# A change to a kernel

A Trainium2 kernel in raw Bass. Each change is traced through the code before it is run; then its result is given, and at the end why.

## The inputs

From the reference program:

~~~python
kernel_name = 'mk_metaformer_d1_conv_nhwc768_r4_23c597'
~~~

The reference program's inputs, by name, type and shape:

~~~text
x: float32 [2, 48, 48, 192]
L0_conv_registers: float32 [16, 192]
L0_conv_qkv_w: float32 [576, 192]
L0_conv_qkv_b: float32 [576]
L0_conv_out_w: float32 [192, 192]
L0_conv_out_b: float32 [192]
L0_ffn_gate_w: float32 [16, 192]
L0_ffn_w1: float32 [16, 512, 192]
L0_ffn_w2: float32 [16, 192, 512]
L0_ffn_w3: float32 [16, 512, 192]
L0_ffn_sw1: float32 [1024, 192]
L0_ffn_sw2: float32 [192, 1024]
L0_ffn_sw3: float32 [1024, 192]
~~~

## The kernel

This version passes the check below. Parts that the changes do not touch are left out, as marked.

~~~python
import itertools
import concourse.bass as bass
from concourse import mybir
from contextlib import ExitStack
def metaformer_block(nc, x, kv_reg_t, wqk, bqk, wv, bv, wo, bo, gate_t, w13a, w13b, w2, sw13, sw2,
                     ident, tri, mask_q, mask_k, token_ids, iota_e, iota_s, list_init, out):
    f32, bf16, i32 = mybir.dt.float32, mybir.dt.bfloat16, mybir.dt.int32
    ALU, ACT, AX = mybir.AluOpType, mybir.ActivationFunctionType, mybir.AxisListType
    ds = bass.ds
    D, SIDE, NB = 192, 48, 12
    BAND = 8 * SIDE
    T = NB * BAND
    NT = T // 128
    QR, QC, HALO = 8, 16, 3
    KR, MC, WC = QR + 2 * HALO, QC + 2 * HALO, 8 + 2 * HALO
    NREG, H, E = 16, 12, 16
    NWIN = KR * WC
    NKEY = NWIN + NREG
    CHUNK = (7 * WC, 7 * WC + NREG)
    NMASK = 330
    PADT = HALO * SIDE
    COL0 = [min(max(8 * j - HALO, 0), SIDE - WC) for j in range(6)]
    MASK0 = [min(max(QC * c - HALO, 0), SIDE - MC) for c in range(3)]
    EDGE = (0, 1, 5)
    EX, INTER = 16, 512
    SINTER = 1024
    SLOTS = 2 * T // 128 + EX
    V8, AHEAD = 8, 7
    USED = (2 * T - EX) // 128 + EX
    RING = 4
    XW = 256
    NBATCH = 3 * NT
    ctx = ExitStack()
    with ctx:
        def sem(name):
            return ctx.enter_context(nc.semaphore(name))
        def sems(name, n):
            return [sem(f"{name}{i}") for i in range(n)]
        v_dram = nc.dram_tensor("v_dram", (T + 2 * PADT, H * 32), f32).ap()
        xn_dram = nc.dram_tensor("xn_dram", (T + 128, XW), f32).ap()
        xt_dram = nc.dram_tensor("xt_dram", (D, T), f32).ap()
        acc_dram = nc.dram_tensor("acc_dram", (T + 128, D), f32).ap()
        list_dram = nc.dram_tensor("list_dram", (128 * SLOTS, 2), i32).ap()
        top = nc.sbuf_usable_end // 64 * 64 - 128
        cursor = [(nc.sbuf_base + 63) // 64 * 64]
        def place(name, shape, dt, at=None):
            size = 2 if dt == bf16 else 4
            for n in shape[1:]:
                size *= n
            size = (size + 31) // 32 * 32
            where = cursor[0] if at is None else at[0]
            t = nc.alloc_sbuf_tensor_at(name, shape, dt, offset=where)
            if at is None:
                cursor[0] += size
            else:
                at[0] += size
            return t
# ... lines 58 to 69 left out
        at = [arena]
        k_T = place("k_T", [128, 2, T + 2 * PADT], f32, at)
        q_T = place("q_T", [128, 3, T], f32, at)
        qk_end = at[0]
        k_reg = place("k_reg", [128, 2, NREG], f32, at)
        k_win = place("k_win", [128, 3, 2, 2, NKEY], f32, at)
        mask_ks = place("mask_ks", [128, 3, 3, NMASK], bf16, at)
        mask_qn = place("mask_qn", [128, 128], bf16, at)
        mask_qs = place("mask_qs", [128, 128], bf16, at)
        vst = place("vst", [128, 3, 2, 2, H * 32], f32, at)
        probs = place("probs", [128, 2, 4, NKEY], f32, at)
        probsT = place("probsT", [128, 2, 2, 512], f32, at)
        nmax = place("nmax", [128, 2, 4], f32, at)
        o_raw = place("o_raw", [128, H, 32], f32, at)
        o_rs = place("o_rs", [128, H], f32, at)
# ... lines 85 to 102 left out
        parity = place("parity", [128, 2], f32, at)
        q_scale = place("q_scale", [128, 2], f32, at)
# ... lines 105 to 110 left out
        a_xnT = place("a_xnT", [128, 2, 2, BAND], f32, at)
        a_v = place("a_v", [128, 2, 3, H * 32], f32, at)
        a_st = place("a_st", [128, 3, 6], f32, at)
        a_mv = place("a_mv", [128, 3, 2], f32, at)
        a_ve = place("a_ve", [128, 3], f32, at)
        a_rs = place("a_rs", [128, 3], f32, at)
        zeros = place("zeros", [128, 2 * H * 32], f32, at)
        reg_m = place("reg_m", [128, NREG], f32, at)
        reg_tl = place("reg_tl", [128, NREG], f32, at)
        reg_v = place("reg_v", [NREG, H * 32], f32, at)
        assert at[0] <= top, at[0]
        at = [arena]
        w13r = place("w13r", [128, RING, 3, INTER], f32, at)
# ... lines 124 to 132 left out
        at = [stage]
        w2_sb = place("w2_sb", [128, EX, 4, D], f32, at)
        after_w2 = at[0]
        at = [stage]
# ... lines 137 to 153 left out
        at = [after_w2]
        c_x2 = place("c_x2", [128, 3, D], f32, at)
        at = [max(b_end, at[0])]
# ... lines 157 to 161 left out
        ps = ctx.enter_context(nc.psum_tensor("ps", [128, 8, 512], f32))
# ... lines 163 to 165 left out
        s_attn = sem("s_attn")
        s_zero = sem("s_zero")
        s_ones = sem("s_ones")
        s_pad = sem("s_pad")
        s_kpad = sem("s_kpad")
        s_half = sem("s_half")
        s_tz = sem("s_tz")
        s_mq = sem("s_mq")
        s_wo = sem("s_wo")
        r_ps = sem("r_ps")
        r_k = sem("r_k")
        r_v = sem("r_v")
        r_vin = sem("r_vin")
        s_bq = sem("s_bq")
        a_xld = sems("a_xld", 3)
# ... lines 181 to 189 left out
        a_vev = sem("a_vev")
# ... lines 191 to 195 left out
        b_S = sem("b_S")
        b_kreg = sem("b_kreg")
        b_kwin = sem("b_kwin")
        b_nm = sem("b_nm")
        b_exp = sem("b_exp")
        b_T = sem("b_T")
# ... lines 202 to 254 left out
        d_sc = sem("d_sc")
        s_out = sem("s_out")
        passed_pool = sem("passed_pool")
        passed_dve = sem("passed_dve")
        pair_stage = place("pair_stage", [128, 2, 2, 2], i32, [top])
        idx_stage = place("idx_stage", [128, 2, 2], i32, [top + 64])
        WEIGHTS, BIASES, ATTN = 13, 15, 33
        def patch(dram, i, c, w):
            return dram[ds(i * BAND, BAND), :].rearrange("(r c) d -> r c d", c=SIDE)[
                :, QC * c:QC * (c + 1), 0:w]
        def turns(eng, n, body, last=None, apart=1):
            for j in range(apart):
                body(j)
            with eng.Fori(apart, n - 1 if last else n) as j:
                body(j)
            if last:
                last(n - 1)
        def head_of(b, r):
            return 2 * r + b if b < 2 else (8, 10, 9, 11)[r]
        def copies_by(batch):
            on_dve = batch + 1 - (batch + 3) // 3
            return on_dve, 2 * (batch + 1) - on_dve
        block = ctx.enter_context(nc.Block())
        @block.sync
        def _(sp):
            def load_band(n):
                if n >= 3:
                    sp.wait_ge(a_norm, n - 2)
                sp.dma_start(a_x[:, n % 3, :, :], x[n * BAND:(n + 1) * BAND, :].rearrange(
                    "(s p) d -> p s d", p=128)).then_inc(a_xld[n % 3], 16)
# ... lines 285 to 287 left out
            for rows, at0 in ((wqk[:, 0, :, :], 0), (wqk[0:32, 1, :, :], 96)):
                wide_w = rows.rearrange("p j x -> p (j x)")
                n = wide_w.shape[0]
                for g, lo, hi, to in ((0, 0, 128, 0), (1, 192, 320, 0), (2, 128, 192, 0), (2, 320, 384, 64)):
                    sp.dma_start(w_m[at0:at0 + n, g, to:to + hi - lo], wide_w[:, lo:hi]).then_inc(s_w, 16)
            wide_w = wqk[32:96, 1, :, :].rearrange("p j x -> p (j x)")
            for g, half, lo, hi, to in ((0, 0, 0, 128, 0), (1, 1, 192, 320, 0), (2, 0, 128, 192, 0),
                                        (2, 0, 320, 384, 64)):
                sp.dma_start(w_t[64 * half:64 * half + 64, g, to:to + hi - lo], wide_w[:, lo:hi]).then_inc(s_w, 16)
            sp.dma_start(bv_sb[:], bv).then_inc(s_w, 16)
            load_band(2)
            def store_v(n):
                sp.wait_ge(a_vev, 3 * n + 3)
                sp.dma_start(v_dram[PADT + n * BAND:PADT + (n + 1) * BAND, :].rearrange("(s p) d -> p s d", p=128),
                             a_v[:, n % 2, :, :]).then_inc(a_vst[n % 2], 16)
            for dst, src in ((bo_sb, bo), (gate_sb, gate_t), (tri_sb, tri.bitcast(bf16)), (ids_sb, token_ids),
                             (iotas_sb, iota_s)):
                sp.dma_start(dst[:], src).then_inc(s_attn, 16)
            load_band(3)
            for r in range(4):
                sp.dma_start(mask_qn[32 * r:32 * r + 24, :], mask_q.bitcast(bf16)).then_inc(s_attn, 16)
                for e, i in enumerate(EDGE):
                    sp.dma_start(mask_ks[32 * r:32 * r + 24, e, :, :].rearrange("p c x -> p (c x)"),
                                 mask_k[:, i * 3 * NMASK:(i + 1) * 3 * NMASK].bitcast(bf16)).then_inc(s_attn, 16)
            load_band(4)
            store_v(0)
            sp.wait_ge(s_wo, 1)
            for b in range(3):
                for r in range(4):
                    h = head_of(b, r)
                    sp.dma_start(wo_sb[32 * r + 16 * (b % 2):32 * r + 16 * (b % 2) + 16, b // 2, :],
                                 wo[32 * (h % 4):32 * (h % 4) + 16, h // 4, :]).then_inc(s_attn, 16)
            sp.dma_start(list_dram.rearrange("(p s) w -> p (s w)", p=128), list_init).then_inc(l_init, 16)
            sp.wait_ge(s_zero, 1)
# ... lines 322 to 327 left out
            for c in range(3):
                for p in range(2):
                    sp.dma_start(vst[7 * WC:7 * WC + NREG, c, p, 1, :], reg_v[:, :]).then_inc(r_vin, 16)
            def tile_in(m):
                i, c = m // 3, m % 3
# ... lines 333 to 348 left out
            def tile_out(m):
                i, c = m // 3, m % 3
                sp.wait_ge(b_x2, m + 1)
                sp.dma_start(patch(acc_dram, i, c, D), x2[:, c, :]).then_inc(b_x2st[c], 16)
                sp.wait_ge(b_xn2, 2 * m + 2)
                sp.dma_start(patch(xn_dram, i, c, XW), xn2[:, c, :]).then_inc(b_xn2st[c], 16)
                sp.wait_ge(b_xT, m + 1)
                sp.dma_start(xt_dram.rearrange("(k p) t -> p k t", k=2)[:, :, 128 * m:128 * (m + 1)],
                             xn2T[:, c, :, :]).then_inc(b_xTst[c], 16)
# ... lines 358 to 374 left out
            def load_x(n):
                tokens = ds(n * BAND, BAND)
                sp.dma_start(c_x[:, n % 2, 0, :], xt_dram[0:128, tokens]).then_inc(c_xld[n % 2], 16)
                for k in range(2):
                    sp.dma_start(c_x[64 * k:64 * (k + 1), n % 2, 1, :],
                                 xt_dram[128:192, tokens]).then_inc(c_xld[n % 2], 16)
            NW = 2 * (NB - EX // 2)
            def load_w13(j):
                if j >= RING:
                    sp.wait_ge(d_a, j - RING + 1)
                    sp.wait_ge(d_b, j - RING + 1)
                e = sp.value_load(slot_expert[0:1, j:j + 1], min_val=0, max_val=EX - 1)
                sp.dma_start(w13r[:, j % RING, 0:2, :], w13a[:, ds(e, 1), :, :].squeeze(1)).then_inc(d_up[j % RING], 16)
                sp.dma_start(w13r[:, j % RING, 2, :], w13b[:, ds(e, 1), :].squeeze(1)).then_inc(d_up[j % RING], 16)
            def load_x2(n):
                for s in range(3):
                    sp.dma_start(c_x2[:, s, :], patch(acc_dram, n, s, D)).then_inc(c_x2ld, 16)
# ... lines 392 to 430 left out
        def _(pool):
            nc.gpsimd.memset(minus_half[:], -0.5).then_inc(s_half, 1)
            pool.wait_ge(s_half, 1)
            def root_a(n):
                pool.wait_ge(a_var, n + 1)
                nc.gpsimd.tensor_tensor(a_rs[:, :], a_ve[:, :], minus_half[:, :], ALU.pow).then_inc(a_pow, 1)
            nc.gpsimd.memset(reg_v[:, :], 1.0).then_inc(s_ones, 1)
            nc.gpsimd.memset(a_v[:, :, :, :], 1.0).then_inc(s_ones, 1)
            nc.gpsimd.memset(zeros[:], 0.0).then_inc(s_zero, 1)
            nc.gpsimd.memset(wo_sb[:, :, :], 0.0).then_inc(s_wo, 1)
            nc.gpsimd.memset(o_n[:, :, :, :], 0.0).then_inc(s_wo, 1)
            for at0 in (0, PADT + T):
                nc.gpsimd.memset(k_T[:, :, at0:at0 + PADT], 0.0).then_inc(s_kpad, 1)
            for n in range(NB):
                root_a(n)
            def stage_tile(m):
                c = m % 3
                pool.wait_ge(b_xld[c], 16 * (m // 3) + 16)
                if m >= 3:
                    pool.wait_ge(b_x2, m - 2)
                nc.gpsimd.tensor_tensor(xb[:, c, :], x_p[:, c, :], bo_sb[:, :], ALU.add).then_inc(b_xb, 1)
            def root(m):
                pool.wait_ge(b_var, m + 1)
                nc.gpsimd.tensor_tensor(b_rs[:, :], b_ve[:, :], minus_half[:, 0:1], ALU.pow).then_inc(b_pow, 1)
            def normalize_o(m):
                pool.wait_ge(b_ors, m + 1)
                pool.wait_ge(b_oT, 2 * m)
                raw = o_raw[:, :, :].rearrange("p (b q) d -> p b q d", b=3)
                rs = o_rs[:, :].rearrange("p (b q) -> p b q", b=3)
                for b in range(3):
                    nc.gpsimd.tensor_tensor(o_n[:, b // 2, :, 16 * (b % 2):16 * (b % 2) + 16], raw[:, b, :, 0:16],
                                            rs[:, b, :].unsqueeze(2).broadcast_to([128, 4, 16]),
                                            ALU.mult).then_inc(b_on, 1)
            pool.wait_ge(s_attn, 16 * ATTN)
            def windows(m):
                i, c = m // 3, m % 3
                if m >= 3:
                    pool.wait_ge(b_S, 24 * (m - 2))
                for p in range(2):
                    c0 = COL0[2 * c + p]
                    for g in range(2):
                        rows = k_T[:, g, i * BAND:i * BAND + KR * SIDE].rearrange("p (r c) -> p r c", c=SIDE)
                        nc.gpsimd.tensor_copy(k_win[:, m % 3, p, g, 0:NWIN].rearrange("p (r c) -> p r c", c=WC),
                                              rows[:, :, c0:c0 + WC]).then_inc(b_kwin, 1)
            def row_norm(m):
                c = m % 3
                pool.wait_ge(b_pow, m + 1)
                if m >= 3:
                    pool.wait_ge(b_xn2st[c], 16 * (m // 3))
                    pool.wait_ge(b_xTps, m - 2)
                for lo, hi, at0 in ((0, D, 0), (128, D, D)):
                    nc.gpsimd.tensor_scalar(xn2[:, c, at0:at0 + hi - lo], x2[:, c, lo:hi], b_mv[:, 0:1],
                                            b_rs[:, 0:1], ALU.subtract, ALU.mult).then_inc(b_xn2, 1)
# ... lines 484 to 525 left out
            def gather(j):
                if j >= V8:
                    pool.wait_ge(d_xTps, j - V8 + 1)
                pool.sem_inc(passed_pool, 1)
                nc.gpsimd.indirect_dma_start(xg[:, j % V8, :], None, xn_dram, bass.IndirectOffsetOnAxis(
                    ap=lists[:, j, 0:1], axis=0)).then_inc(d_g[j % V8], 16)
            def add_rows(j):
                pool.wait_ge(d_y, j + 1)
                if j:
                    pool.wait_ge(d_sc, 16 * j)
                pool.sem_inc(passed_pool, 1)
                nc.gpsimd.indirect_dma_start(acc_dram, bass.IndirectOffsetOnAxis(
                    ap=lists[:, j, 0:1], axis=0), ys[:, j % V8, :], None,
                    compute_op=ALU.add).then_inc(d_sc, 16)
# ... lines 540 to 547 left out
        def _(act):
# ... lines 549 to 561 left out
            def xnT_out(n):
                act.wait_ge(a_xTps, n + 1)
                nc.scalar.copy(a_xnT[:, n % 2, :, :], ps[:, 0:2, 0:BAND]).then_inc(a_xnTev, 1)
            def q_out(n, k):
                return nc.scalar.activation(
                    q_T[:, k, n * BAND:(n + 1) * BAND].rearrange("p (c r x) -> p r c x", c=SIDE // 8, x=8),
                    ps[:, 2, 0:BAND].rearrange("p (r c x) -> p r c x", c=SIDE // 8, x=8), ACT.Identity,
                    bias=q_bias[:, 0, k:k + 1], scale=q_scale[:, k:k + 1])
            def last_heads(n):
                for k in range(2):
                    nc.scalar.activation(
                        q_T[64 * k:64 * k + 64, 2, n * BAND:(n + 1) * BAND].rearrange(
                            "p (c r x) -> p r c x", c=SIDE // 8, x=8),
                        ps[0:64, 4, 0:BAND].rearrange("p (r c x) -> p r c x", c=SIDE // 8, x=8), ACT.Identity,
                        bias=q_bias[0:64, 1, k:k + 1], scale=q_scale[0:64, k:k + 1])
                for k in range(2):
                    ins = nc.scalar.activation(k_T[64 * k:64 * k + 64, 1, PADT + n * BAND:PADT + (n + 1) * BAND],
                                               ps[64:128, 4, 0:BAND], ACT.Identity, bias=b_qk[64:128, 2:3])
                return ins
            xnT_out(0)
            act.wait_ge(s_bias, 16 * BIASES)
            act.wait_ge(s_bq, 1)
            for n in range(NB):
                if n + 1 < NB:
                    xnT_out(n + 1)
                act.wait_ge(a_gps, 3 * n + 1)
                q_out(n, 0)
                q_out(n, 1).then_inc(a_qev, 1)
                act.wait_ge(a_gps, 3 * n + 3)
                last_heads(n).then_inc(a_qev, 1)
                if 6 <= n < 10:
                    r = n - 6
                    act.wait_ge(s_attn, 16 * ATTN)
                    nc.scalar.copy(mask_qs[32 * r:32 * r + 24, :].rearrange("p (c r x) -> p r c x", c=2, x=8),
                                   mask_qn[32 * r:32 * r + 24, :].rearrange("p (r c x) -> p r c x", c=2, x=8)
                                   ).then_inc(s_mq, 1)
            def exps(batch):
                for r in range(4):
                    act.wait_ge(b_nm, 3 * batch + min(r, 2) + 1)
                    if batch >= 2:
                        act.wait_ge(b_T, 2 * batch - 2)
                    nc.scalar.activation(probs[:, batch % 2, r, :], ps[:, r, 0:NKEY], ACT.Exp,
                                         bias=nmax[:, batch % 2, r:r + 1]).then_inc(b_exp, 1)
            def probsT_out(batch, half):
                act.wait_ge(b_T, 2 * batch + half + 1)
                if batch >= 2:
                    act.wait_ge(b_V, 4 * batch - 4)
                nc.scalar.copy(probsT[0:CHUNK[1], batch % 2, half, :], ps[0:CHUNK[1], 4 + half, :]).then_inc(b_TcA, 1)
            def xn2T_out(m):
                act.wait_ge(b_xTps, m + 1)
                if m >= 3:
                    act.wait_ge(b_xTst[m % 3], 16 * (m // 3))
                nc.scalar.copy(xn2T[:, m % 3, :, :], ps[0:96, 7, 0:256]).then_inc(b_xT, 1)
            for turn in range(NBATCH + 3):
                if turn < NBATCH:
# ... lines 617 to 621 left out
                if turn % 3 == 2 and 0 <= turn // 3 - 3 < NT:
                    xn2T_out(turn // 3 - 3)
            def silus(lo, hi):
                for q in range(lo, hi):
                    act.wait_ge(c_a, q + 1)
                    if q >= 2:
                        act.wait_ge(c_h, q - 1)
                    nc.scalar.activation(s_sg[:, q % 2, :], ps[:, 2 * (q % 3), 0:BAND], ACT.Silu).then_inc(c_silu, 1)
            def xT_out(j):
                act.wait_ge(d_xTps, j + 1)
                if j >= 2:
                    act.wait_ge(d_a, j - 1)
                    act.wait_ge(d_b, j - 1)
                nc.scalar.copy(xa[:, j % 2, :], ps[:, 4 + j % 2, 0:XW]).then_inc(d_xTev, 1)
            def d_silus(j):
                act.wait_ge(d_a, j + 1)
                if j >= 2:
                    act.wait_ge(d_h, j - 1)
                nc.scalar.activation(m_sg[:, j % 2, :], ps[:, 2 * (j % 2), :], ACT.Silu).then_inc(d_silu, 1)
            silus(0, 4)
# ... lines 642 to 644 left out
            silus(6, 8)
            act.wait_ge(r_sub, 1)
            nc.scalar.activation(rt[1][:], rt[0][:], ACT.Exp).then_inc(r_exp, 1)
            silus(8, 8 * NB)
            xT_out(0)
# ... lines 650 to 654 left out
        def _(dve):
            steps = [0]
            def step(ins):
                ins.then_inc(dve_s, 1)
                steps[0] += 1
                dve.wait_ge(dve_s, steps[0])
            def scales():
                dve.wait_ge(s_ident, 16)
                dve.wait_ge(s_bias, 16 * BIASES)
                step(nc.vector.tensor_reduce(parity[:, :], ident_sb[:, :].rearrange("p (a b x) -> p b a x", a=4, b=2),
                                             AX.XY, ALU.add))
                step(nc.vector.tensor_scalar(q_scale[:, :], parity[:, :], 0.25, None, ALU.mult))
                nc.vector.tensor_scalar(q_bias[:, 0, :], q_scale[:, :], b_qk[:, 0:1], None, ALU.mult)
                nc.vector.tensor_scalar(q_bias[0:64, 1, :], q_scale[0:64, :], b_qk[0:64, 2:3], None,
                                        ALU.mult).then_inc(s_bq, 1)
            def stats(n):
                dve.wait_ge(a_xld[n % 3], 16 * (n // 3) + 16)
                for s in range(3):
                    ins = nc.vector.bn_stats(a_st[:, s, :], a_x[:, n % 3, s, :])
                step(ins)
                dve.sem_inc(passed_dve, 1)
                for s in range(3):
                    ins = nc.vector.bn_aggr(a_mv[:, s, :], a_st[:, s, :])
                step(ins)
                nc.vector.tensor_scalar(a_ve[:, :], a_mv[:, :, 1], 1e-6, None, ALU.add).then_inc(a_var, 1)
            def normalize(n):
                dve.wait_ge(a_pow, n + 1)
                if n >= 2:
                    dve.wait_ge(a_xTps, n - 1)
                for s in range(3):
                    for lo, hi, at0 in ((0, D, 0), (128, D, D)):
                        ins = nc.vector.tensor_scalar(a_xn[:, n % 2, s, at0:at0 + hi - lo], a_x[:, n % 3, s, lo:hi],
                                                      a_mv[:, s, 0:1], a_rs[:, s:s + 1], ALU.subtract, ALU.mult)
                ins.then_inc(a_norm, 1)
            def v_add(n, s):
                w = 3 * n + s
                dve.wait_ge(a_vps, w + 1)
                nc.vector.tensor_tensor(a_v[:, n % 2, s, :].rearrange("p (h x) -> p h x", x=32)[:, :, 0:16],
                                        ps[:, 5 + s, 0:D].rearrange("p (h d) -> p h d", d=16),
                                        bv_sb[:, :].rearrange("p (h d) -> p h d", d=16), ALU.add).then_inc(a_vev, 1)
            stats(0)
            normalize(0)
# ... lines 697 to 699 left out
            dve.wait_ge(r_ps, 2)
            dve.wait_ge(s_w, 16 * WEIGHTS)
            dve.wait_ge(s_ones, 2)
            nc.vector.tensor_scalar(k_reg[:, 0, :], ps[:, 6, 0:NREG], b_qk[:, 1:2], None, ALU.add)
# ... lines 704 to 707 left out
            nc.vector.tensor_tensor(reg_v[:, :].rearrange("p (h x) -> p h x", x=32)[:, :, 0:16],
                                    ps[0:NREG, 7, 0:D].rearrange("p (h d) -> p h d", d=16),
                                    bv_sb[0:NREG, :].rearrange("p (h d) -> p h d", d=16), ALU.add).then_inc(r_v, 1)
            for n in range(NB):
                if n + 2 < NB:
                    stats(n + 2)
                dve.wait_ge(a_gps, 3 * n + 2)
                nc.vector.tensor_scalar(k_T[:, 0, PADT + n * BAND:PADT + (n + 1) * BAND], ps[:, 3, 0:BAND],
                                        b_qk[:, 1:2], None, ALU.add).then_inc(a_kev, 1)
                if n >= 2:
                    dve.wait_ge(a_vst[n % 2], 16 * (n // 2))
                v_add(n, 0)
                v_add(n, 1)
                v_add(n, 2)
                if n + 2 < NB:
                    normalize(n + 2)
            dve.wait_ge(a_qev, 2 * NB)
            dve.wait_ge(a_vev, 3 * NB)
            nc.vector.memset(ps[:, 4:6, :], 0.0).then_inc(s_tz, 1)
            def maxima(batch):
                dve.wait_ge(b_S, 8 * batch + 8)
                if batch >= 2:
                    dve.wait_ge(b_exp, 4 * batch - 4)
                for lo, hi in ((0, 1), (1, 2), (2, 4)):
                    nc.vector.tensor_reduce(nmax[:, batch % 2, lo:hi], ps[:, lo:hi, 0:NKEY], AX.X, ALU.max,
                                            negate=True).then_inc(b_nm, 1)
            def probsT_out(batch):
                dve.wait_ge(b_T, 2 * batch + 1)
                if batch >= 2:
                    dve.wait_ge(b_V, 4 * batch - 4)
                nc.vector.tensor_copy(probsT[0:CHUNK[1], batch % 2, 0, :], ps[0:CHUNK[1], 4, :]).then_inc(b_TcD, 1)
            def o_turn(m):
                dve.wait_ge(b_V, 12 * m + 12)
                if m >= 3:
                    dve.wait_ge(b_gps, m - 2)
                if m:
                    dve.wait_ge(b_on, 3 * m)
                nc.vector.transpose(o_raw[:, :, :].rearrange("p h x -> p (h x)"), ps[:, 6, 0:3 * 128]).then_inc(b_oraw, 1)
            def o_sums(m):
                dve.wait_ge(b_oraw, m + 1)
                nc.vector.reciprocal(o_rs[:, :], o_raw[:, :, 16]).then_inc(b_ors, 1)
            def o_back(m):
                dve.wait_ge(b_on, 3 * m + 3)
                dve.wait_ge(b_Pps, m)
                for a in range(2):
                    nc.vector.transpose(oT[:, a, :].rearrange("p (r h x) -> p h r x", h=2, x=8),
                                        o_n[:, a, :, :].rearrange("p q x -> p (q x)").rearrange(
                                            "p (h r x) -> p h r x", h=2, x=8)).then_inc(b_oT, 1)
            def add_x(m):
                c = m % 3
                dve.wait_ge(b_Pps, m + 1)
                dve.wait_ge(b_xb, m + 1)
                if m >= 3:
                    dve.wait_ge(b_x2st[c], 16 * (m // 3))
                    dve.wait_ge(b_xn2, 2 * (m - 2))
                nc.vector.tensor_tensor(x2[:, c, :], ps[:, 7, 0:D], xb[:, c, :], ALU.add).then_inc(b_x2, 1)
            def row_stats(m):
                dve.wait_ge(b_x2, m + 1)
                if m:
                    dve.wait_ge(b_xn2, 2 * m)
                step(nc.vector.bn_stats(b_st[:, :], x2[:, m % 3, :]))
                dve.sem_inc(passed_dve, 1)
                step(nc.vector.bn_aggr(b_mv[:, :], b_st[:, :]))
                nc.vector.tensor_scalar(b_ve[:, :], b_mv[:, 1:2], 1e-5, None, ALU.add).then_inc(b_var, 1)
            def logits_out(m):
                dve.wait_ge(b_gps, m + 1)
                nc.vector.tensor_copy(logits[:, m, :], ps[:, 6, BAND:BAND + E]).then_inc(b_lg, 1)
            maxima(0)
            dve.wait_ge(s_wo, 2)
            for turn in range(NBATCH + 3):
                t, k = turn // 3, turn % 3
                if 1 <= turn <= NBATCH and k != 1:
                    probsT_out(turn - 1)
                if k == 0 and 0 <= t - 2 < NT:
# ... lines 782 to 795 left out
            def wide(a):
                return a[:, :].unsqueeze(2).broadcast_to([128, NT, E])
            def narrow(a):
                return a.unsqueeze(1).broadcast_to([128, NT, E])
            def by_tile(a):
                return a[:].rearrange("p e n -> p n e")
            def flat(a):
                return a[:].rearrange("p e n -> p (e n)")
# ... lines 804 to 859 left out
            def take(route, n):
                for ins in itertools.islice(route, n):
                    step(ins)
            def chunk(q):
                dve.wait_ge(c_silu, q + 1)
                dve.wait_ge(c_b, q + 1)
                v.tensor_tensor(s_h[:, q % 8, :], s_sg[:, q % 2, :], ps[:, 2 * (q % 3) + 1, 0:BAND],
                                ALU.mult).then_inc(c_h, 1)
            def add_z(n):
                for s in range(3):
                    w = 3 * n + s
                    dve.wait_ge(c_zps, w + 1)
                    dve.wait_ge(c_x2ld, 48 * n + 48)
                    v.tensor_tensor(c_x2[:, s, :], ps[:, 6 + w % 2, 0:D], c_x2[:, s, :], ALU.add).then_inc(c_z, 1)
            def band(n, route=(), pace=0):
                for m in range(8):
                    chunk(8 * n + m)
                    take(route, pace)
                take(route, 99)
                add_z(n)
# ... lines 880 to 899 left out
            def h_out(j):
                dve.wait_ge(d_silu, j + 1)
                dve.wait_ge(d_b, j + 1)
                if j >= 2:
                    dve.wait_ge(d_yps, j - 1)
                nc.vector.tensor_tensor(m_h[:, j % 2, :], m_sg[:, j % 2, :], ps[:, 2 * (j % 2) + 1, :],
                                        ALU.mult).then_inc(d_h, 1)
            def y_out(j):
                dve.wait_ge(d_yps, j + 1)
                if j >= V8:
                    dve.wait_ge(d_sc, 16 * (j - V8 + 1))
                nc.vector.tensor_scalar(ys[:, j % V8, :], ps[:, 6 + j % 2, 0:D], lists[:, j, 1:2].bitcast(f32), None,
                                        ALU.mult).then_inc(d_y, 1)
            for j in range(USED):
                h_out(j)
                if j:
                    y_out(j - 1)
            y_out(USED - 1)
        @block.tensor
        def _(pe):
            mm, tr = nc.tensor.matmul, nc.tensor.transpose
            lo, hi = slice(0, 64), slice(64, 128)
            def transpose_x(n):
                pe.wait_ge(a_norm, n + 1)
                pe.wait_ge(a_xnTev, n)
                for c in range(2):
                    for s in range(3):
                        ins = tr(ps[:, c, 128 * s:128 * (s + 1)], a_xn[:, n % 2, s, 128 * c:128 * (c + 1)],
                                 ident_sb[:, :])
                ins.then_inc(a_xTps, 1)
            def group_main(n, g):
                mm(ps[:, 2 + g, 0:BAND], w_m[:, g, :], a_xnT[:, n % 2, 0, :], start=True, stop=False)
            def group_tail(n, g, half):
                mm(ps[:, 2 + g, 0:BAND], w_t[half, g, :], a_xnT[half, n % 2, 1, :], start=False,
                   stop=True).then_inc(a_gps, 1)
            def v_main(n, s):
                mm(ps[:, 5 + s, 0:D], a_xnT[:, n % 2, 0, 128 * s:128 * (s + 1)], wv_m[:, :], start=True, stop=False)
            def v_tail(n, s, half):
                mm(ps[:, 5 + s, 0:D], a_xnT[half, n % 2, 1, 128 * s:128 * (s + 1)], wv_t[half, :], start=False,
                   stop=True).then_inc(a_vps, 1)
            pe.wait_ge(s_ident, 16)
            transpose_x(0)
            pe.wait_ge(s_w, 16 * WEIGHTS)
            pe.wait_ge(s_bias, 16 * BIASES)
            mm(ps[:, 6, 0:NREG], w_m[:, 1, :], reg_m[:, :], start=True, stop=False)
            mm(ps[:, 6, 0:NREG], w_t[hi, 1, :], reg_tl[hi, :], start=False, stop=True)
            mm(ps[:, 5, 0:NREG], w_m[:, 2, :], reg_m[:, :], start=True, stop=False)
            mm(ps[:, 5, 0:NREG], w_t[lo, 2, :], reg_tl[lo, :], start=False, stop=True).then_inc(r_ps, 1)
            mm(ps[0:NREG, 7, 0:D], reg_m[:, :], wv_m[:, :], start=True, stop=False)
            mm(ps[0:NREG, 7, 0:D], reg_tl[lo, :], wv_t[lo, :], start=False, stop=True).then_inc(r_ps, 1)
            for n in range(NB):
                pe.wait_ge(a_xnTev, n + 1)
# ... lines 952 to 957 left out
                for s in range(3):
                    if n:
                        pe.wait_ge(a_vev, 3 * n - 2 + s)
                    if n == 0 and s == 0:
                        pe.wait_ge(r_k, 1)
                        pe.wait_ge(r_v, 1)
                    v_main(n, s)
                if n + 1 < NB:
                    transpose_x(n + 1)
                if n:
                    pe.wait_ge(a_qev, 2 * n)
                group_main(n, 2)
                group_tail(n, 0, lo)
                group_tail(n, 1, hi)
                group_tail(n, 2, lo)
                v_tail(n, 0, hi)
                v_tail(n, 1, hi)
                v_tail(n, 2, lo)
            pe.wait_ge(s_attn, 16 * ATTN)
            pe.wait_ge(s_kpad, 2)
            pe.wait_ge(a_kev, NB)
            pe.wait_ge(a_qev, 2 * NB)
            pe.wait_ge(a_vev, 3 * NB)
            pe.wait_ge(s_tz, 1)
            pe.wait_ge(s_mq, 4)
            pe.wait_ge(b_kreg, 6)
            def scores(batch):
                m, b = batch // 3, batch % 3
                i, c = m // 3, m % 3
                edge = {0: 0, 5: 2}.get(i % 6, 1)
                pe.wait_ge(b_exp, 4 * batch)
                def query(r, p):
                    at0 = i * BAND + 128 * c + 64 * p
                    return q_T[32 * r:32 * r + 32, b, at0:at0 + 64]
                def out(r, p, lo, hi):
                    return ps[64 * p:64 * p + 64, r, lo:hi]
                if b == 0:
                    pe.wait_ge(b_kwin, 4 * m + 4)
                for r in range(4):
                    for p in range(2):
                        mm(out(r, p, 0, NKEY), query(r, p), k_win[32 * r:32 * r + 32, m % 3, p, b // 2, :],
                           start=True, stop=False, skip_group_check=True)
                for r in range(4):
                    for p in range(2):
                        c0 = COL0[2 * c + p] - MASK0[c]
                        here = mask_ks[32 * r:32 * r + 24, edge, c, 0:KR * MC].rearrange(
                            "p (r c) -> p r c", c=MC)[:, :, c0:c0 + WC]
                        mm(out(r, p, 0, NWIN), mask_qs[32 * r:32 * r + 24, 64 * p:64 * p + 64], here, start=False, stop=True,
                           skip_group_check=True).then_inc(b_S, 1)
            def probs_T(batch):
                for r in range(4):
                    pe.wait_ge(b_exp, 4 * batch + r + 1)
                    if batch and r % 2 == 0:
                        on_dve, on_act = copies_by(batch - 1)
                        pe.wait_ge(b_TcD, on_dve)
                        pe.wait_ge(b_TcA, on_act)
                    at0 = 0
                    for k in range(2):
                        col = 256 * (r % 2) + 128 * k
                        ins = tr(ps[0:CHUNK[k], 4 + r // 2, col:col + 128], probs[:, batch % 2, r, at0:at0 + CHUNK[k]],
                                 ident_sb[:, :])
                        at0 += CHUNK[k]
                    if r % 2:
                        ins.then_inc(b_T, 1)
            def values(batch):
                m, b = batch // 3, batch % 3
# ... lines 1024 to 1041 left out
            def project(m):
                pe.wait_ge(b_oT, 2 * m + 2)
                if m >= 2:
                    pe.wait_ge(b_xT, m - 1)
                for a in range(2):
                    ins = mm(ps[:, 7, 0:D], oT[:, a, :], wo_sb[:, a, :],
                             start=a == 0, stop=a == 1)
                ins.then_inc(b_Pps, 1)
            def token_T(m):
                pe.wait_ge(b_xn2, 2 * m + 2)
                pe.wait_ge(b_x2, min(m + 2, NT))
                if m:
                    pe.wait_ge(b_xT, m)
                for k in range(2):
                    ins = tr(ps[0:96, 7, 128 * k:128 * (k + 1)], xn2[:, m % 3, 96 * k:96 * (k + 1)], ident_sb[:, :])
                ins.then_inc(b_xTps, 1)
            def gate(m):
                pe.wait_ge(b_xT, m + 1)
                if m:
                    pe.wait_ge(b_lg, m)
                for k in range(2):
                    ins = mm(ps[:, 6, BAND:BAND + E], xn2T[:, m % 3, k, :], gate_sb[:, k, :], start=k == 0, stop=k == 1)
                ins.then_inc(b_gps, 1)
# ... lines 1065 to 1080 left out
            def count_pairs(k, made):
                for a in range(2):
                    ins = mm(ps[:, 6 + a, 0:E // 2 * NT], tri_sb[:, k, :],
                             rt_m[:, E // 2 * a:E // 2 * (a + 1), :].rearrange("p e n -> p (e n)"),
                             start=True, stop=True)
                ins.then_inc(made, 1)
            def part(n, m, k, half, first=False):
                bank = 2 * ((8 * n + m) % 3) + k
                return mm(ps[:, bank, 0:BAND], sw13a_sb[half, k, 128 * m:128 * (m + 1)], c_x[half, n % 2, 0, :],
                          start=first, stop=not first)
            def tail(n, m, k, half):
                bank = 2 * ((8 * n + m) % 3) + k
                return mm(ps[:, bank, 0:BAND], sw13b_sb[half, 128 * m:128 * (m + 1)], c_x[half, n % 2, 1, :],
                          start=False, stop=False)
            def chunk_two_thirds(n, m):
                q = 8 * n + m
                if q >= 3:
                    pe.wait_ge(c_silu, q - 2)
                    pe.wait_ge(c_h, q - 2)
                part(n, m, 0, lo, first=True)
                part(n, m, 1, hi, first=True)
                tail(n, m, 0, lo).then_inc(c_lo, 1)
                tail(n, m, 1, hi).then_inc(c_hi, 1)
            def chunk_rest(n, m):
                q = 8 * n + m
                pe.wait_ge(c_hi, q + 1)
                part(n, m, 1, lo).then_inc(c_b, 1)
                pe.wait_ge(c_lo, q + 1)
                part(n, m, 0, hi).then_inc(c_a, 1)
            def two_chunks(n, m):
                if m == 0:
                    pe.wait_ge(c_xld[n % 2], 48 * (n // 2) + 48)
                chunk_two_thirds(n, m)
                chunk_two_thirds(n, m + 1)
                chunk_rest(n, m)
                chunk_rest(n, m + 1)
# ... lines 1117 to 1156 left out
            def x_T(j):
                pe.wait_ge(d_g[j % V8], 16 * (j // V8) + 16)
                if j >= 2:
                    pe.wait_ge(d_xTev, j - 1)
                for k in range(2):
                    ins = tr(ps[:, 4 + j % 2, 128 * k:128 * (k + 1)], xg[:, j % V8, 128 * k:128 * (k + 1)],
                             ident_sb[:, :])
                ins.then_inc(d_xTps, 1)
# ... lines 1165 to 1182 left out
            def y_mm(j):
                e = pe.value_load(slot_expert[0:1, j:j + 1], min_val=0, max_val=EX - 1)
                pe.wait_ge(d_h, j + 1)
                if j >= 2:
                    pe.wait_ge(d_y, j - 1)
                for k in range(4):
                    ins = mm(ps[:, 6 + j % 2, 0:D], m_h[:, j % 2, 128 * k:128 * (k + 1)],
                             w2_sb[:].rearrange("p e k d -> p (e k d)")[:, ds(e * (4 * D) + k * D, D)],
                             start=k == 0, stop=k == 3)
                ins.then_inc(d_yps, 1)
# ... lines 1193 to 1203 left out
def _lay_out(x, L0_conv_registers, L0_conv_qkv_w, L0_conv_qkv_b, L0_conv_out_w, L0_conv_out_b,
             L0_ffn_gate_w, L0_ffn_w1, L0_ffn_w2, L0_ffn_w3, L0_ffn_sw1, L0_ffn_sw2, L0_ffn_sw3):
    import numpy as np
    def arr(a):
        return np.asarray(a)
    def halves(w):
        return np.ascontiguousarray(w.reshape(2, 96, -1).transpose(1, 0, 2))
    D, H = 192, 12
# ... lines 1212 to 1232 left out
    def bf(a):
        return (np.ascontiguousarray(a, np.float32).view(np.uint32) >> 16).astype(np.uint16)
# ... lines 1235 to 1264 left out
def kernel(**inputs):
# ... lines 1266 to 1270 left out
    for name, a in _lay_out(**inputs).items():
        arrays[f"in_{name}"] = a
        args.append(nc.dram_tensor(f"in_{name}", a.shape, _mybir.dt.from_np(a.dtype), kind="ExternalInput").ap())
    out = nc.dram_tensor("out", (4608, 192), _mybir.dt.float32, kind="ExternalOutput").ap()
# ... lines 1275 to 1278 left out
~~~

## The check

Each version is built for the chip and then run in the instruction-level simulator with its race detector on. The run must end, and the outputs must be finite and agree with the reference within bounds. A version can fail by a data race, a semaphore race, a deadlock, NaN or inf, wrong values, a read of memory that it has not written, or a refusal by the build. The simulator fills memory that was never written with NaN and refuses most reads of bytes that still belong to an earlier tile. The race detector takes semaphore waits and drains, with what follows from them, as order. Queue order serves between TensorE's matmuls and transposes, except in the row-tile case below; on another engine it does not order a compute instruction's write after an earlier compute instruction's read, whatever the distance. It also counts as data races, when nothing orders them, two engines on one PSUM bank and 32-partition quadrant, reads included; two matmuls from different row tiles of one tiling mode into one bank and quadrant; and two Pool instructions in which different Q7 cores both read or both write the same 16 partitions, the cores being counted from each operand's start partition. A wait on an engine's compute instruction covers its earlier compute instructions. Most reads of SBUF or PSUM bytes last written under another tensor's name are refused, padding included.

## Change 1, to the kernel above

~~~diff
--- before.py
+++ after.py
@@ -73,9 +73,7 @@
         qk_end = at[0]
         k_reg = place("k_reg", [128, 2, NREG], f32, at)
         k_win = place("k_win", [128, 3, 2, 2, NKEY], f32, at)
-        mask_ks = place("mask_ks", [128, 3, 3, NMASK], bf16, at)
-        mask_qn = place("mask_qn", [128, 128], bf16, at)
-        mask_qs = place("mask_qs", [128, 128], bf16, at)
+        bmask = place("bmask", [128, 9, NKEY], bf16, at)
         vst = place("vst", [128, 3, 2, 2, H * 32], f32, at)
         probs = place("probs", [128, 2, 4, NKEY], f32, at)
         probsT = place("probsT", [128, 2, 2, 512], f32, at)
@@ -114,6 +112,9 @@
         a_mv = place("a_mv", [128, 3, 2], f32, at)
         a_ve = place("a_ve", [128, 3], f32, at)
         a_rs = place("a_rs", [128, 3], f32, at)
+        mask_ks = place("mask_ks", [24, 3, 3, NMASK], bf16, at)
+        mask_qn = place("mask_qn", [24, 128], bf16, at)
+        mask_qs = place("mask_qs", [24, 128], bf16, at)
         zeros = place("zeros", [128, 2 * H * 32], f32, at)
         reg_m = place("reg_m", [128, NREG], f32, at)
         reg_tl = place("reg_tl", [128, NREG], f32, at)
@@ -170,7 +171,12 @@
         s_kpad = sem("s_kpad")
         s_half = sem("s_half")
         s_tz = sem("s_tz")
+        s_mask = sem("s_mask")
         s_mq = sem("s_mq")
+        s_mps = sem("s_mps")
+        s_mev = sem("s_mev")
+        s_mvd = sem("s_mvd")
+        s_mz = sem("s_mz")
         s_wo = sem("s_wo")
         r_ps = sem("r_ps")
         r_k = sem("r_k")
@@ -258,7 +264,7 @@
         passed_dve = sem("passed_dve")
         pair_stage = place("pair_stage", [128, 2, 2, 2], i32, [top])
         idx_stage = place("idx_stage", [128, 2, 2], i32, [top + 64])
-        WEIGHTS, BIASES, ATTN = 13, 15, 33
+        WEIGHTS, BIASES, ATTN = 13, 15, 17
         def patch(dram, i, c, w):
             return dram[ds(i * BAND, BAND), :].rearrange("(r c) d -> r c d", c=SIDE)[
                 :, QC * c:QC * (c + 1), 0:w]
@@ -269,6 +275,8 @@
                 body(j)
             if last:
                 last(n - 1)
+        def mask_pair(bank, n):
+            return ps[:, bank, 0:n * NWIN].rearrange("p (n x) -> p n x", n=n)
         def head_of(b, r):
             return 2 * r + b if b < 2 else (8, 10, 9, 11)[r]
         def copies_by(batch):
@@ -304,11 +312,10 @@
                              (iotas_sb, iota_s)):
                 sp.dma_start(dst[:], src).then_inc(s_attn, 16)
             load_band(3)
-            for r in range(4):
-                sp.dma_start(mask_qn[32 * r:32 * r + 24, :], mask_q.bitcast(bf16)).then_inc(s_attn, 16)
-                for e, i in enumerate(EDGE):
-                    sp.dma_start(mask_ks[32 * r:32 * r + 24, e, :, :].rearrange("p c x -> p (c x)"),
-                                 mask_k[:, i * 3 * NMASK:(i + 1) * 3 * NMASK].bitcast(bf16)).then_inc(s_attn, 16)
+            sp.dma_start(mask_qn[:, :], mask_q.bitcast(bf16)).then_inc(s_mask, 16)
+            for e, i in enumerate(EDGE):
+                sp.dma_start(mask_ks[:, e, :, :].rearrange("p c x -> p (c x)"),
+                             mask_k[:, i * 3 * NMASK:(i + 1) * 3 * NMASK].bitcast(bf16)).then_inc(s_mask, 16)
             load_band(4)
             store_v(0)
             sp.wait_ge(s_wo, 1)
@@ -437,6 +444,7 @@
             nc.gpsimd.memset(reg_v[:, :], 1.0).then_inc(s_ones, 1)
             nc.gpsimd.memset(a_v[:, :, :, :], 1.0).then_inc(s_ones, 1)
             nc.gpsimd.memset(zeros[:], 0.0).then_inc(s_zero, 1)
+            nc.gpsimd.memset(bmask[:, :, NWIN:NKEY], 0.0).then_inc(s_mz, 1)
             nc.gpsimd.memset(wo_sb[:, :, :], 0.0).then_inc(s_wo, 1)
             nc.gpsimd.memset(o_n[:, :, :, :], 0.0).then_inc(s_wo, 1)
             for at0 in (0, PADT + T):
@@ -587,21 +595,23 @@
                 act.wait_ge(a_gps, 3 * n + 1)
                 q_out(n, 0)
                 q_out(n, 1).then_inc(a_qev, 1)
+                if n == NB - 1:
+                    act.wait_ge(s_mps, 4)
+                    for g in range(2):
+                        nc.scalar.activation(bmask[:, 2 * g:2 * g + 2, 0:NWIN], mask_pair(g, 2), ACT.Copy,
+                                             scale=-1.0).then_inc(s_mev, 1)
                 act.wait_ge(a_gps, 3 * n + 3)
                 last_heads(n).then_inc(a_qev, 1)
-                if 6 <= n < 10:
-                    r = n - 6
-                    act.wait_ge(s_attn, 16 * ATTN)
-                    nc.scalar.copy(mask_qs[32 * r:32 * r + 24, :].rearrange("p (c r x) -> p r c x", c=2, x=8),
-                                   mask_qn[32 * r:32 * r + 24, :].rearrange("p (r c x) -> p r c x", c=2, x=8)
-                                   ).then_inc(s_mq, 1)
+                if n == 1:
+                    act.wait_ge(s_mask, 64)
+                    nc.scalar.copy(mask_qs[:, :].rearrange("p (c r x) -> p r c x", c=2, x=8),
+                                   mask_qn[:, :].rearrange("p (r c x) -> p r c x", c=2, x=8)).then_inc(s_mq, 1)
             def exps(batch):
                 for r in range(4):
-                    act.wait_ge(b_nm, 3 * batch + min(r, 2) + 1)
-                    if batch >= 2:
-                        act.wait_ge(b_T, 2 * batch - 2)
-                    nc.scalar.activation(probs[:, batch % 2, r, :], ps[:, r, 0:NKEY], ACT.Exp,
-                                         bias=nmax[:, batch % 2, r:r + 1]).then_inc(b_exp, 1)
+                    act.wait_ge(b_nm, 4 * batch + r + 1)
+                    here = probs[:, batch % 2, r, :]
+                    nc.scalar.activation(here, here, ACT.Exp, bias=nmax[:, batch % 2, r:r + 1],
+                                         scale=-1.0).then_inc(b_exp, 1)
             def probsT_out(batch, half):
                 act.wait_ge(b_T, 2 * batch + half + 1)
                 if batch >= 2:
@@ -663,7 +673,7 @@
                 dve.wait_ge(s_bias, 16 * BIASES)
                 step(nc.vector.tensor_reduce(parity[:, :], ident_sb[:, :].rearrange("p (a b x) -> p b a x", a=4, b=2),
                                              AX.XY, ALU.add))
-                step(nc.vector.tensor_scalar(q_scale[:, :], parity[:, :], 0.25, None, ALU.mult))
+                step(nc.vector.tensor_scalar(q_scale[:, :], parity[:, :], -0.25, None, ALU.mult))
                 nc.vector.tensor_scalar(q_bias[:, 0, :], q_scale[:, :], b_qk[:, 0:1], None, ALU.mult)
                 nc.vector.tensor_scalar(q_bias[0:64, 1, :], q_scale[0:64, :], b_qk[0:64, 2:3], None,
                                         ALU.mult).then_inc(s_bq, 1)
@@ -723,14 +733,23 @@
                     normalize(n + 2)
             dve.wait_ge(a_qev, 2 * NB)
             dve.wait_ge(a_vev, 3 * NB)
+            dve.wait_ge(s_mps, 9)
+            for g, lo, hi in ((5, 4, 6), (6, 6, 8), (7, 8, 9)):
+                nc.vector.tensor_scalar(bmask[:, lo:hi, 0:NWIN], mask_pair(g, hi - lo), -1.0, None,
+                                        ALU.mult).then_inc(s_mvd, 1)
+            dve.wait_ge(s_mvd, 3)
             nc.vector.memset(ps[:, 4:6, :], 0.0).then_inc(s_tz, 1)
             def maxima(batch):
-                dve.wait_ge(b_S, 8 * batch + 8)
+                m = batch // 3
+                which = 3 * {0: 0, 5: 2}.get(m // 3 % 6, 1) + m % 3
                 if batch >= 2:
                     dve.wait_ge(b_exp, 4 * batch - 4)
-                for lo, hi in ((0, 1), (1, 2), (2, 4)):
-                    nc.vector.tensor_reduce(nmax[:, batch % 2, lo:hi], ps[:, lo:hi, 0:NKEY], AX.X, ALU.max,
-                                            negate=True).then_inc(b_nm, 1)
+                    dve.wait_ge(b_T, 2 * batch - 2)
+                for r in range(4):
+                    dve.wait_ge(b_S, 8 * batch + 2 * r + 2)
+                    nc.vector.tensor_tensor_reduce(probs[:, batch % 2, r, :], ps[:, r, 0:NKEY], bmask[:, which, :], 1.0,
+                                                   3.0e38, ALU.add, ALU.min,
+                                                   nmax[:, batch % 2, r:r + 1]).then_inc(b_nm, 1)
             def probsT_out(batch):
                 dve.wait_ge(b_T, 2 * batch + 1)
                 if batch >= 2:
@@ -772,6 +791,8 @@
             def logits_out(m):
                 dve.wait_ge(b_gps, m + 1)
                 nc.vector.tensor_copy(logits[:, m, :], ps[:, 6, BAND:BAND + E]).then_inc(b_lg, 1)
+            dve.wait_ge(s_mev, 2)
+            dve.wait_ge(s_mz, 1)
             maxima(0)
             dve.wait_ge(s_wo, 2)
             for turn in range(NBATCH + 3):
@@ -919,6 +940,16 @@
         def _(pe):
             mm, tr = nc.tensor.matmul, nc.tensor.transpose
             lo, hi = slice(0, 64), slice(64, 128)
+            def mask_product(q):
+                bank = q // 2 if q < 4 else 5 + (q - 4) // 2
+                col = NWIN * (q % 2)
+                edge, c = q // 3, q % 3
+                for p in range(2):
+                    c0 = COL0[2 * c + p] - MASK0[c]
+                    here = mask_ks[:, edge, c, 0:KR * MC].rearrange("p (r c) -> p r c", c=MC)[:, :, c0:c0 + WC]
+                    ins = mm(ps[64 * p:64 * p + 64, bank, col:col + NWIN], mask_qs[:, 64 * p:64 * p + 64], here,
+                             start=True, stop=True, skip_group_check=True)
+                ins.then_inc(s_mps, 1)
             def transpose_x(n):
                 pe.wait_ge(a_norm, n + 1)
                 pe.wait_ge(a_xnTev, n)
@@ -962,6 +993,10 @@
                         pe.wait_ge(r_k, 1)
                         pe.wait_ge(r_v, 1)
                     v_main(n, s)
+                if n + 1 == NB:
+                    pe.wait_ge(s_mq, 1)
+                    for q in range(4):
+                        mask_product(q)
                 if n + 1 < NB:
                     transpose_x(n + 1)
                 if n:
@@ -973,37 +1008,30 @@
                 v_tail(n, 0, hi)
                 v_tail(n, 1, hi)
                 v_tail(n, 2, lo)
+            pe.wait_ge(a_vev, 3 * NB)
+            for q in range(4, 9):
+                mask_product(q)
             pe.wait_ge(s_attn, 16 * ATTN)
             pe.wait_ge(s_kpad, 2)
             pe.wait_ge(a_kev, NB)
             pe.wait_ge(a_qev, 2 * NB)
-            pe.wait_ge(a_vev, 3 * NB)
             pe.wait_ge(s_tz, 1)
-            pe.wait_ge(s_mq, 4)
+            pe.wait_ge(s_mev, 2)
             pe.wait_ge(b_kreg, 6)
             def scores(batch):
                 m, b = batch // 3, batch % 3
                 i, c = m // 3, m % 3
-                edge = {0: 0, 5: 2}.get(i % 6, 1)
-                pe.wait_ge(b_exp, 4 * batch)
                 def query(r, p):
                     at0 = i * BAND + 128 * c + 64 * p
                     return q_T[32 * r:32 * r + 32, b, at0:at0 + 64]
-                def out(r, p, lo, hi):
-                    return ps[64 * p:64 * p + 64, r, lo:hi]
                 if b == 0:
                     pe.wait_ge(b_kwin, 4 * m + 4)
                 for r in range(4):
+                    if batch:
+                        pe.wait_ge(b_nm, 4 * batch - 3 + r)
                     for p in range(2):
-                        mm(out(r, p, 0, NKEY), query(r, p), k_win[32 * r:32 * r + 32, m % 3, p, b // 2, :],
-                           start=True, stop=False, skip_group_check=True)
-                for r in range(4):
-                    for p in range(2):
-                        c0 = COL0[2 * c + p] - MASK0[c]
-                        here = mask_ks[32 * r:32 * r + 24, edge, c, 0:KR * MC].rearrange(
-                            "p (r c) -> p r c", c=MC)[:, :, c0:c0 + WC]
-                        mm(out(r, p, 0, NWIN), mask_qs[32 * r:32 * r + 24, 64 * p:64 * p + 64], here, start=False, stop=True,
-                           skip_group_check=True).then_inc(b_S, 1)
+                        mm(ps[64 * p:64 * p + 64, r, 0:NKEY], query(r, p), k_win[32 * r:32 * r + 32, m % 3, p, b // 2, :],
+                           start=True, stop=True, skip_group_check=True).then_inc(b_S, 1)
             def probs_T(batch):
                 for r in range(4):
                     pe.wait_ge(b_exp, 4 * batch + r + 1)
~~~

### Trace

1. Hunks in order.
 - Tiles: `bmask` [128,9,212] bf16 replaces `mask_ks/mask_qn/mask_qs`, which return with 24 partitions after `a_rs`.
 - Semaphores: `s_mask, s_mps, s_mev, s_mvd, s_mz` are new. `ATTN` goes 33 to 17. `mask_pair` is new.
 - SP: four mask DMAs on `s_mask`. Pool: memset of `bmask` columns 196:212.
 - ACT: evacuates banks 0,1 into `bmask` 0..3, makes one `mask_qs` copy at n=1, and runs `exps` in place on `probs`.
 - DVE: `q_scale` is negated, banks 5..7 go to `bmask` 4..8, and `maxima` becomes `tensor_tensor_reduce`. Waits precede `maxima(0)`.
 - PE: `mask_product` into banks 0,1,5,6,7; `scores` loses its mask matmuls and its `b_exp` wait and gains a `b_nm` wait.

2. Space. Removed from the first part: 3·3·330·2=5940, padded to 5952, plus 256 and 256, so 6464. Added there: 9·212·2=3816, padded to 3840, for a net -2624. The 6464 comes back after `a_rs`, so the end asserted by `at[0] <= top` may rise by 3840. `arena` and most of lines 85 to 110 are left out, so no total can be formed. This remains a residual risk.

3. Semaphore constants. `s_attn`: 5 DMAs (bo, gate, tri, ids, iotas) plus 3·4=12 for wo gives 17. `s_mask`: 1+3=4 DMAs, 64 in all, and ACT waits for the full 64. `load_band(3)` before them needs `a_norm` ≥ 1, which `normalize(0)` gives. ACT at n=1 therefore cannot be stuck on SP.

4. Mask factors. `mask_qn` is written by DMA and read by ACT after `s_mask` 64. `mask_qs` is written by ACT, then `s_mq` 1, which PE awaits before q=0. `mask_ks` reaches PE through ACT's wait and `s_mq`. Both operands are bf16, start at partition 0, and K=24. The column order `(c r x)` agrees with `q_T`, and `64 * p` selects the half just as the score outputs do.

5. Banks 0 and 1, at n=11. Does a transpose still live there? `pe.wait_ge(a_xnTev, n + 1)` gives 12, so the last copy out has ended; `transpose_x(n + 1)` is skipped. q=0,1 fill bank 0 columns 0:196 and 196:392, and q=2,3 bank 1; 392 ≤ 512. Each matmul has `start=True, stop=True`, so a cleared bit in the other half changes no data. ACT waits `s_mps` 4 and reads. PE goes on to banks 2..7 only. `scores(0)` rewrites banks 0,1 after `pe.wait_ge(s_mev, 2)`.

6. A cycle at n=11? ACT waits `a_gps` 34, then `s_mps` 4. PE issues the four products before `pe.wait_ge(a_qev, 22)`, which ACT met at n=10, and before the tails. The products need only `s_mq`, given at n=1. No cycle.

7. Banks 5..7. q=4,5 go to 5, q=6,7 to 6, q=8 to 7. `pe.wait_ge(a_vev, 3 * NB)` stands before them, so DVE has read every v result, hence the v matmuls have ended too. DVE waits `s_mps` 9, reads (5,4:6), (6,6:8), (7,8:9), then `dve.wait_ge(s_mvd, 3)` before the memset of banks 4 and 5. That wait closes the write after read in bank 5. Bank 4 is covered by `a_qev` 24. PE touches 5..7 again only after `s_tz`.

8. Who writes `bmask` before the first read? Entries 0..3: ACT, `s_mev` 2. Entries 4..8: DVE, `s_mvd` 3. Columns 196:212: Pool, `s_mz` 1. DVE waits for all before `maxima(0)`, and the pieces are disjoint. 

9. Values. With `-0.25` both query scale and bias flip sign, since `q_bias` is built from `q_scale`. PSUM holds -s; `bmask` holds -mask; `probs` = -(s+mask). The minimum, seeded 3.0e38, is -max. `Exp` with `scale=-1.0` and that bias gives exp(s+mask-max), at most 1. Register columns add 0. `which` = 3·edge+c matches `edge, c = q // 3, q % 3`. Is bf16 storage of the product harmful? `_lay_out` is partly left out. The factors are already bf16; if allowed positions are 0 and others large negative, rounding is harmless, which the left-out lines would settle.

10. Legality. `tensor_tensor_reduce` has one PSUM input and one SBUF input with an fp32 [128,1] result, which keeps the limit of one PSUM tensor input that the Trainium skill gives for VectorE. ACT and DVE write bf16 only to SBUF. The Pool memset stays in SBUF. ACTIVATE with immediate scale fits `func(scale*in+bias)`. The signature of the reduce builder is not visible.

11. Partial waits on `b_S`. Can threshold 8b+2r+2 be met by the wrong matmul, as the four r use different row tiles? The Trainium skill says matmuls start and complete in program order, tiles included. For batch 0: 2, 4, 6, 8. For batch 50, r=1: 404, the second matmul of r=1. For batch 107, r=3: 864=8·108. `windows` keeps 24 per tile, and eight increments per batch remain.

12. Bank reuse without `b_exp`. `scores(1)` r=0 waits `b_nm` 1, r=3 waits 4: DVE's read of that bank for batch 0. For batch 107, r=3 the wait is 428=4·107. ACT no longer reads banks 0..3. For batch 0, bank 2 is covered by `a_qev` and bank 3 by `a_kev`. After B, `probs_T` waits `b_exp`, which follows `b_nm`, so later PE writes to these banks are ordered after DVE's reads.

13. `probs` and `nmax`. DVE writes slot batch%2 after `b_exp` 4·batch-4 (exps of batch-2 done) and `b_T` 2·batch-2 (its transposes done). ACT follows with `b_nm` 4·batch+r+1. The removed ACT wait on `b_T` is inherited through `b_nm`. No reader is left unordered.

14. New deadlock from DVE's `b_T` wait? At turn t, if `maxima(t+1)` is issued there, it needs `probs_T(t-1)`, which needs exps(t-1) and the copies of t-2; DVE did its own at turn t-1 at the latest. In turns with k≠1 DVE already waits half 0 of the same transpose. `exps(t+1)` held the same threshold before. The exact loop lines are left out, but the printed dependencies point backward only.

15. Later overlays. `bmask` now lives until DVE's last reduce, while the old masks died at the last `b_S`. Could an expert-weight load over those bytes be gated only by `b_S`? The calls of `load_w13`, the load of `w2_sb` and `stage` are left out; `k_T` and `q_T` alone take 39168+55296=94464 bytes below `bmask`, against 24576+49152 for `w13r` and `w2_sb`, plus a few unprinted tiles. An overlap before the end of B is not shown.

16. Weighing. No printed line gives a fault. The riskiest new access is DVE's write of `probs` in `maxima`, closed by `dve.wait_ge(b_T, 2 * batch - 2)` together with `b_exp`. What remains is unseen: the space total, the overlay gating and the mask magnitudes. The forecast is a pass.

Verdict before the run: it passes the check (chance of passing: 76 in 100).

### Result

The version passed the check. It also gave the right result on a Trainium2 chip.

## Why change 1 passed

A near version failed with a data race:

~~~text
RaceCondition: Single-core race (core 0)
WRITE(ps) without proper synchronization with prior op READ(ps) which is DVE instruction #213, but this WRITE is only synchronized with DVE instructions through #212.
Prior Instruction I-7571 : DVE TensorScalarPtr wait:S[s_mps]>=9 out=[dt.bfloat16@bmask_64_set+848:[[1908, 128], [212, 2], [1, 196]]] in=[dt.float32@ps_set+2560:[[4096, 128], [1, 392]], -1] op0=AluOpType.mult reverse0=False op1=AluOpType.bypass reverse1=False apply_transpose=False is_tensor_scalar_addr=False is_scalar_tensor_tensor=False is_tensor_tensor_scan=False negate_second_output=False  update:S[s_mvd]++1
[cut]
~~~

From that version to this one:

~~~diff
--- before.py
+++ after.py
@@ -738,4 +738,5 @@
                 nc.vector.tensor_scalar(bmask[:, lo:hi, 0:NWIN], mask_pair(g, hi - lo), -1.0, None,
                                         ALU.mult).then_inc(s_mvd, 1)
+            dve.wait_ge(s_mvd, 3)
             nc.vector.memset(ps[:, 4:6, :], 0.0).then_inc(s_tz, 1)
             def maxima(batch):
@@ -792,5 +793,4 @@
                 nc.vector.tensor_copy(logits[:, m, :], ps[:, 6, BAND:BAND + E]).then_inc(b_lg, 1)
             dve.wait_ge(s_mev, 2)
-            dve.wait_ge(s_mvd, 3)
             dve.wait_ge(s_mz, 1)
             maxima(0)
~~~

The easiest place to break was PSUM bank 5 at the end of the projection phase. DVE reads it into `bmask` with `for g, lo, hi in ((5, 4, 6), (6, 6, 8), (7, 8, 9))` and then overwrites it with `nc.vector.memset(ps[:, 4:6, :], 0.0)`. By the check's rule, queue order on DVE does not order a write after an earlier read, so a wait or an explicit drain must stand between them. `dve.wait_ge(s_mvd, 3)` is that wait: three increments come from the three conversions, so all three have ended before the memset.

The near version had the same wait only before `maxima(0)`, after the memset. Its message names the prior READ as the conversion with `wait:S[s_mps]>=9` and `ps_set+2560`. In a 4096-element partition row, 2560 is 5·512, bank 5; the output offset 848 is 4·212, entry 4. The WRITE's own line is cut, but it is the memset: that is the only write between the wait's two places in the diff, and PE writes bank 5 again only after `s_tz`, which the memset raises.

The moved wait still serves `maxima`, which reads entries 4 to 8 later on the same engine. The ACT-made entries and Pool's zero columns keep `s_mev` and `s_mz`.

The trace in hindsight. The forecast was right. Step 7 decided it: it names bank 5 as read and then cleared, and `dve.wait_ge(s_mvd, 3)` as what orders the two, exactly the pair in the near version's message. Step 8 covers the second use of that wait. Recounted: 5 + 12 = 17 for `s_attn`, 8·108 = 864 for `b_S`, 4·107 = 428 for `b_nm`, 39168 + 55296 = 94464 bytes. Steps 2, 9, 10, 14 and 15 leaned on left-out lines or an unseen signature: the space total, the mask magnitudes in bf16, the reduce builder, the turn order and the overlay of later weights. The pass settles these doubts for this build and these inputs, and the chip run confirms the values.

To carry over. When a change makes an engine read a PSUM bank that the same engine then clears, check that a wait that covers those reads, or an explicit drain, stands before the clearing write, since under this check queue order on VectorE does not order a write after an earlier read.
